# A change to a kernel

A Trainium2 kernel in Tile for eight cores. Each change is traced through the code before it is run; then its result is given, and at the end why.

## The inputs

From the reference program:

~~~python
kernel_name = 'mk_recurrent_d2_jaxref_r8_622134'
~~~

The reference program's inputs, by name, type and shape, before any split over the cores:

~~~text
L0_attn_x: bfloat16 [16, 256, 256]
L0_attn_nu_log: bfloat16 [32]
L0_attn_theta_log: bfloat16 [32]
L0_attn_B_re: bfloat16 [32, 256]
L0_attn_B_im: bfloat16 [32, 256]
L0_attn_C_re: bfloat16 [256, 32]
L0_attn_C_im: bfloat16 [256, 32]
L0_attn_D: bfloat16 [256]
L0_ffn_proj1: bfloat16 [1024, 256]
L0_ffn_proj1_bias: bfloat16 [1024]
L0_ffn_proj2: bfloat16 [256, 1024]
L0_ffn_proj2_bias: bfloat16 [256]
L0_ffn_gate_w: bfloat16 [256, 8]
L1_attn_Wq: bfloat16 [256, 3072]
L1_attn_Wkv_a: bfloat16 [256, 128]
L1_attn_kv_norm_w: bfloat16 [64]
L1_attn_Wkv_b: bfloat16 [64, 4096]
L1_attn_Wo: bfloat16 [2048, 256]
L1_ffn_base_w: bfloat16 [256, 256]
L1_ffn_base_b: bfloat16 [256]
L1_ffn_router_w: bfloat16 [8, 256]
L1_ffn_router_b: bfloat16 [8]
L1_ffn_lora_A: bfloat16 [8, 256, 16]
L1_ffn_lora_B: bfloat16 [8, 16, 256]
~~~

## The kernel

This version passes the check below.

~~~python
import ml_dtypes
import numpy as np
import concourse.bass as bass
import concourse.tile as tile
from concourse import mybir
from concourse.libnrt import PhysicalAddress
from concourse.replica_groups import get_dma_mask_from_physical, logical_to_physical_core_id
F32 = mybir.dt.float32
BF = mybir.dt.bfloat16
ACT = mybir.ActivationFunctionType
ALU = mybir.AluOpType
AX = mybir.AxisListType
MUL, ADD, SUB = ALU.mult, ALU.add, ALU.subtract
PI = float(np.pi)
SCALE = float(1.0 / np.sqrt(192.0))
MAGIC = 12582912.0
C1 = 6.28125
C2 = float(2 * np.pi - 6.28125)
CORES = ("core_a", "core_b", "hbm")
GROUP = [list(range(8))]
def input_shard_spec():
    return {
        "L0_attn_x": (CORES, None, None),
        "L1_attn_Wq": (None, CORES),
        "L1_attn_Wkv_b": (None, CORES),
        "L1_attn_Wo": (CORES, None),
    }
class _InOrder:
    def __init__(self, tc, engine):
        self.tc, self.engine, self.on = tc, engine, False
    def __getattr__(self, name):
        emit = getattr(self.engine, name)
        def call(*args, **kwargs):
            ins = emit(*args, **kwargs)
            if self.on:
                self.tc.keep_in_program_order(ins)
            return ins
        return call
def _consts():
    bf = ml_dtypes.bfloat16
    ident = np.eye(128, dtype=np.float32)
    src = np.array([0] * 32 + [1] * 32 + [0] * 32 + [1] * 32)
    dst = np.array([0] * 32 + [1] * 32 + [1] * 32 + [0] * 32)
    lane = np.arange(128) % 32
    dup = ((src[:, None] == dst[None, :]) & (lane[:, None] == lane[None, :])).astype(np.float32)
    one = np.zeros((128, 128), dtype=np.float32)
    one[0] = 1.0
    freqs = 1.0 / 10000.0 ** (np.arange(0, 64, 2, dtype=np.float32) / np.float32(64.0))
    t = np.arange(256, dtype=np.float32)
    ang = (t[:, None] * freqs[None, :].astype(np.float32)).astype(np.float64)
    cos, sin = np.cos(ang), np.sin(ang)
    cosT = np.concatenate([cos.T] * 4, axis=0)
    sinT = np.concatenate([sin.T, -sin.T] * 2, axis=0)
    first = np.concatenate([ident, dup, one], axis=1).astype(bf)
    trig = np.concatenate([cosT, sinT], axis=1).astype(bf)
    tok = np.stack([np.concatenate([cos, cos], 1), np.concatenate([sin, sin], 1)], axis=1)
    tok = tok.reshape(2, 128, 2, 64).transpose(1, 2, 0, 3).reshape(128, 256).astype(np.float32)
    return first, trig, tok
def kernel(tc, ins, outs):
    nc = tc.nc
    out = outs[0]
    first_np, trig_np, tok_np = _consts()
    first_d = nc.inline_tensor(first_np, name="cfirst")
    trig_d = nc.inline_tensor(trig_np, name="ctrig")
    tok_d = nc.inline_tensor(tok_np, name="ctok")
    V, S, G, T = (_InOrder(tc, e) for e in (nc.vector, nc.scalar, nc.gpsimd, nc.tensor))
    with (
        tc.tile_pool(name="w", bufs=1) as w,
        tc.tile_pool(name="wk", bufs=2) as wk,
        tc.tile_pool(name="ps", bufs=2, space=bass.MemoryType.PSUM) as ps,
    ):
        def sb(shape, dt, name):
            return w.tile(shape, dt, name=name)
        def pa(shape, dt=F32, name="pa"):
            return ps.tile(list(shape), dt, name=name, tag="a", bufs=4)
        def pS(shape, dt=F32, name="pS"):
            return ps.tile(list(shape), dt, name=name, tag="S", bufs=2)
        x = sb([128, 4, 256], BF, "x")
        xv = ins["L0_attn_x"][:].rearrange("b (t p) d -> p (b t) d", p=128)
        cb = sb([128, 384], BF, "cb")
        ident, dup, one = cb[:, 0:128], cb[:, 128:256], cb[:, 256:384]
        vec = sb([10, 128], BF, "vec")
        dummy = sb([128, 1], F32, "dummy")
        V.memset(dummy[:], 0.0)
        heat = sb([128, 512], BF, "heat")
        V.memset(heat[:], 0.0)
        ph = pS((128, 2, 512))
        def warm(n, pin=True):
            for i in range(n):
                ins = T.matmul(ph[:, i % 2, :], heat[:, 0:128], heat[:], start=True, stop=True)
                if pin:
                    tc.keep_in_program_order(ins)
        warm(7, False)
        vec2 = sb([2, 32], BF, "vec2")
        nc.sync.dma_start(x[:, 0:2], xv[:, 0:2])
        nc.scalar.dma_start(cb[:], first_d[:])
        nc.sync.dma_start(vec2[0:1, :], ins["L0_attn_theta_log"][:].unsqueeze(0))
        nc.scalar.dma_start(vec2[1:2, :], ins["L0_attn_nu_log"][:].unsqueeze(0))
        nc.sync.dma_start(x[:, 2:4], xv[:, 2:4])
        S.activation(dummy[:], dummy[:], ACT.Exp)
        p1 = sb([128, 8, 256], BF, "p1")
        nc.sync.dma_start(p1[:], ins["L0_ffn_proj1"][:].rearrange("(t p) e -> p t e", p=128))
        G.dma_start(vec[0:8, :], ins["L0_ffn_proj1_bias"][:].rearrange("(t p) -> t p", p=128))
        G.dma_start(vec[8:10, :], ins["L0_attn_D"][:].rearrange("(t p) -> t p", p=128))
        bb = sb([64, 256], BF, "bb")
        nc.scalar.dma_start(bb[0:32, :], ins["L0_attn_B_re"][:])
        nc.scalar.dma_start(bb[32:64, :], ins["L0_attn_B_im"][:])
        wqs = sb([128, 2, 384], BF, "wqs")
        nc.sync.dma_start(wqs[:], ins["L1_attn_Wq"][:].rearrange("(t p) e -> p t e", p=128))
        kvb = sb([64, 512], BF, "kvb")
        nc.sync.dma_start(kvb[:], ins["L1_attn_Wkv_b"][:])
        wos = sb([128, 2, 256], BF, "wos")
        nc.sync.dma_start(wos[:], ins["L1_attn_Wo"][:].rearrange("(h p) e -> p h e", p=128))
        p2 = sb([128, 2, 1024], BF, "p2")
        nc.sync.dma_start(p2[:], ins["L0_ffn_proj2"][:].rearrange("(t p) h -> p t h", p=128))
        cc = sb([128, 2, 64], BF, "cc")
        nc.sync.dma_start(cc[:, :, 0:32], ins["L0_attn_C_re"][:].rearrange("(t p) n -> p t n", p=128))
        nc.sync.dma_start(cc[:, :, 32:64], ins["L0_attn_C_im"][:].rearrange("(t p) n -> p t n", p=128))
        rows = sb([128, 520], BF, "rows")
        tt = sb([128, 256], F32, "tt")
        G.iota(tt[:], [[1, 256]], base=0, channel_multiplier=0, allow_small_or_imprecise_dtypes=True)
        G.memset(rows[:], 0.0)
        nc.sync.dma_start(rows[0:1, 0:256], ins["L0_ffn_proj2_bias"][:].unsqueeze(0))
        wkva = sb([128, 2, 128], BF, "wkva")
        nc.sync.dma_start(wkva[:], ins["L1_attn_Wkv_a"][:].rearrange("(t p) e -> p t e", p=128))
        tg = sb([128, 2, 256], BF, "tg")
        nc.sync.dma_start(tg[:].rearrange("p c t -> p (c t)"), trig_d[:])
        tok = sb([128, 2, 2, 64], F32, "tok")
        nc.sync.dma_start(tok[:].rearrange("p c t n -> p (c t n)"), tok_d[:])
        kvw = sb([128, 64], BF, "kvw")
        nc.sync.dma_start(kvw[:], ins["L1_attn_kv_norm_w"][:].partition_broadcast(128))
        bw = sb([128, 2, 256], BF, "bw")
        nc.sync.dma_start(bw[:], ins["L1_ffn_base_w"][:].rearrange("(t p) e -> p t e", p=128))
        rw = sb([8, 256], BF, "rw")
        nc.sync.dma_start(rw[:], ins["L1_ffn_router_w"][:])
        nc.sync.dma_start(rows[0:1, 256:512], ins["L1_ffn_base_b"][:].unsqueeze(0))
        nc.sync.dma_start(rows[0:1, 512:520], ins["L1_ffn_router_b"][:].unsqueeze(0))
        la = sb([128, 2, 8, 16], BF, "la")
        for k in range(2):
            nc.sync.dma_start(la[:, k], ins["L1_ffn_lora_A"][:, k * 128:(k + 1) * 128, :].rearrange("e p r -> p e r"))
        lb = sb([128, 256], BF, "lb")
        nc.sync.dma_start(lb[:], ins["L1_ffn_lora_B"][:].rearrange("e r d -> (e r) d"))
        nhalf = sb([128, 2], F32, "nhalf")
        V.memset(nhalf[:], -0.5)
        half = sb([128, 1], F32, "half")
        V.memset(half[:], 0.5)
        off = sb([128, 1], F32, "off")
        V.memset(off[0:64], 0.25)
        V.memset(off[64:128], 0.0)
        sgn = sb([128, 1], F32, "sgn")
        V.memset(sgn[0:96], 1.0)
        V.memset(sgn[96:128], -1.0)
        def transpose_batch(src, dst, nm):
            p = pa([128, 2, 256], BF, nm)
            for k in range(2):
                for i in range(2):
                    T.transpose(p[:, k, i * 128:(i + 1) * 128], src[:, i, k * 128:(k + 1) * 128], ident)
            V.tensor_copy(dst[:], p[:])
        xnT = [sb([128, 2, 256], BF, f"xnT{b}") for b in range(2)]
        p1T = sb([128, 2, 1024], BF, "p1T")
        vT = sb([128, 10], F32, "vT")
        tn = sb([128, 2], F32, "tn")
        vb = sb([128, 8], F32, "vb")
        sm = sb([128, 8], F32, "sm")
        rn = sb([128, 4], F32, "rn")
        trig1 = sb([128, 256], F32, "trig1")
        trig2 = sb([128, 256], F32, "trig2")
        trn = sb([128, 256], F32, "trn")
        rt = sb([128, 256], F32, "rt")
        bT = sb([128, 2, 128], BF, "bT")
        p2T = sb([128, 8, 256], BF, "p2T")
        ccx = sb([128, 2, 128], BF, "ccx")
        cT = sb([128, 256], BF, "cT")
        dD = sb([128, 2, 128], BF, "dD")
        pay = sb([128, 3, 256], BF, "pay")
        wt = sb([128, 8, 768], BF, "wt")
        wka = sb([128, 2, 128], BF, "wka")
        l0n = {}
        xns = [wk.tile([128, 2, 256], BF, name="xn") for b in range(2)]
        for b in range(2):
            l0n[b] = [wk.tile([128, 2, n], F32, name=nm) for nm, n in (("l0st", 6), ("l0mv", 2), ("l0rs", 1))]
        def l0_bn(b, i):
            V.bn_stats(l0n[b][0][:, i, :], x[:, 2 * b + i, :])
        def l0_aggr(b, i):
            V.bn_aggr(l0n[b][1][:, i, :], l0n[b][0][:, i, :])
        def l0_rstd(b):
            st, mv, rs = l0n[b]
            V.tensor_scalar(rs[:, :, 0], mv[:, :, 1], 1e-5, None, ADD)
            G.tensor_tensor(rs[:, :, 0], rs[:, :, 0], nhalf[:], ALU.pow)
        def l0_apply(b, i):
            st, mv, rs = l0n[b]
            V.tensor_scalar(xns[b][:, i, :], x[:, 2 * b + i, :], mv[:, i, 0:1], rs[:, i, 0:1], SUB, MUL)
        def l0_xt(b):
            transpose_batch(xns[b], xnT[b], "xnTp")
        def p1_transpose(k):
            p = pa((128, 1024), BF)
            for h in range(8):
                T.transpose(p[:, h * 128:(h + 1) * 128], p1[:, h, k * 128:(k + 1) * 128], ident)
            if k:
                V.tensor_copy(p1T[:, k, :], p[:])
            else:
                S.copy(p1T[:, k, :], p[:])
        def vec_columns():
            vp = pa((128, 10), BF)
            T.transpose(vp[:], vec[:], ident[0:10, 0:10])
            V.tensor_copy(vT[:], vp[:])
        def gelu_bias():
            V.scalar_tensor_tensor(vb[:], trig2[:, 0:8], 0.0, vT[:, 0:8], MUL, ADD)
        def phase_load():
            vr = sb([2, 4, 32], BF, "vr")
            V.tensor_copy(vr[:], vec2[:].unsqueeze(1).to_broadcast([2, 4, 32]))
            vp = pS((128, 2), BF)
            T.transpose(vp[:], vr[:].rearrange("p a n -> p (a n)"), ident[0:2, 0:2])
            V.tensor_copy(tn[:], vp[:])
            S.activation(sm[:, 3:4], tn[:, 0:1], ACT.Exp)
            S.activation(sm[:, 0:1], tn[:, 1:2], ACT.Exp)
        def phase_step(n):
            if n == 0:
                V.tensor_scalar(rn[:, 0:1], sm[:, 3:4], 1.0 / (2 * PI), None, MUL)
                V.tensor_scalar(sm[:, 1:2], sm[:, 0:1], 1.0, None, ADD)
                S.activation(sm[:, 2:3], sm[:, 1:2], ACT.Exp, scale=-1.0)
                S.activation(dummy[:], sm[:, 2:3], ACT.Sin)
            elif n == 1:
                V.tensor_scalar(rn[:, 1:2], rn[:, 0:1], MAGIC, MAGIC, ADD, SUB)
            elif n == 2:
                V.scalar_tensor_tensor(rn[:, 2:3], rn[:, 1:2], -C1, sm[:, 3:4], MUL, ADD)
            elif n == 3:
                V.scalar_tensor_tensor(rn[:, 3:4], rn[:, 1:2], -C2, rn[:, 2:3], MUL, ADD)
            elif n == 4:
                V.tensor_scalar(sm[:, 4:5], rn[:, 3:4], 1.0 / (2 * PI), None, MUL)
            elif n == 5:
                V.tensor_scalar(trig2[:], tt[:], sm[:, 4:5], off[:], MUL, ADD)
            elif n == 6:
                V.tensor_scalar(trn[:], trig2[:], MAGIC, MAGIC, ADD, SUB)
            else:
                V.tensor_tensor(trig2[:], trig2[:], trn[:], SUB)
                S.activation(trig2[:], trig2[:], ACT.Sin, scale=6.283185)
                S.activation(dummy[:], trig2[:, 0:1], ACT.Gelu)
        def decay_small():
            V.tensor_tensor(sm[:, 5:6], sm[:, 2:3], sm[:, 2:3], MUL)
            V.tensor_scalar(sm[:, 5:6], sm[:, 5:6], -1.0, 1.0, MUL, ADD)
            V.tensor_scalar(sm[:, 5:6], sm[:, 5:6], 0.0, None, ALU.max)
            G.tensor_tensor(sm[:, 5:6], sm[:, 5:6], half[:], ALU.pow)
            G.tensor_scalar(rt[:], tt[:], 0.0, sm[:, 2:3], MUL, ADD)
        def decay_big():
            V.tensor_tensor(sm[:, 6:7], sm[:, 5:6], sgn[:], MUL)
            V.tensor_scalar(trig1[:], trig2[:], sm[:, 6:7], None, MUL)
        def b_transpose():
            p = pa((128, 2, 64), BF)
            for k in range(2):
                T.transpose(p[:, k, :], bb[:, k * 128:(k + 1) * 128], ident[0:64, 0:64])
            V.tensor_copy(bT[:, :, 0:64], p[:])
            V.tensor_copy(bT[:, :, 64:96], p[:, :, 32:64])
            V.tensor_copy(bT[:, :, 96:128], p[:, :, 0:32])
        def p2_transpose(e):
            p = pa((128, 8, 128), BF)
            for h in range(8):
                T.transpose(p[:, h, :], p2[:, e, h * 128:(h + 1) * 128], ident)
            V.tensor_copy(p2T[:, :, e * 128:(e + 1) * 128], p[:])
        def c_transpose():
            G.tensor_copy(ccx[:, :, 0:32], cc[:, :, 0:32])
            G.tensor_scalar(ccx[:, :, 32:64], cc[:, :, 32:64], -1.0, None, MUL)
            G.tensor_scalar(ccx[:, :, 64:96], cc[:, :, 0:32], -1.0, None, MUL)
            G.tensor_scalar(ccx[:, :, 96:128], cc[:, :, 32:64], -1.0, None, MUL)
            p = pa((128, 256), BF)
            for k in range(2):
                T.transpose(p[:, k * 128:(k + 1) * 128], ccx[:, k, :], ident)
            V.tensor_scalar(cT[:], p[:], 0.5, None, MUL)
            for k in range(2):
                G.tensor_scalar(dD[:, k, :], ident, vT[:, 8 + k:9 + k], 0.5, MUL, MUL)
        fold = sb([128, 768], BF, "fold")
        def fold_weights():
            for k in range(2):
                G.tensor_copy(pay[:, 1, k * 128:(k + 1) * 128].rearrange("p (h j i) -> p h j i", h=2, j=2),
                              wqs[:, k, :].rearrange("p (h x) -> p h x", h=2)[:, :, 128:192].rearrange("p h (i j) -> p h j i", j=2))
            p = pa((128, 768), BF)
            for hh in range(2):
                for k in range(2):
                    T.transpose(p[:, hh * 256 + k * 128:hh * 256 + (k + 1) * 128], wqs[:, k, hh * 192:hh * 192 + 128], ident)
            for j in range(4):
                T.transpose(p[:, 512 + j * 64:576 + j * 64], kvb[:, j * 128:(j + 1) * 128], ident[0:64, 0:64])
            V.tensor_copy(fold[:], p[:])
        def fold_send():
            p = pa((128, 2, 256))
            for k in range(2):
                for hh in range(2):
                    T.matmul(p[:, 0, k * 128 + hh * 64:k * 128 + hh * 64 + 64], fold[:, hh * 256 + k * 128:hh * 256 + (k + 1) * 128],
                             fold[:, 512 + 2 * hh * 64:576 + 2 * hh * 64], start=True, stop=True)
            for hh in range(2):
                T.matmul(p[hh * 64:hh * 64 + 64, 1, :], fold[:, 576 + 2 * hh * 64:640 + 2 * hh * 64], wos[:, hh, :], start=True, stop=True)
            l0n["pay"] = p
        def pay_send():
            V.tensor_copy(pay[:, 0:3:2, :], l0n["pay"][:])
            with tc.collective(replica_groups=GROUP, shared_outs=[wt[:]], sems=1) as cx0:
                inc = cx0.remote_dma_broadcast_einops(wt[:], pay[:].rearrange("p a c -> p (a c)"), remote_sem=cx0.sems[0], repeat="R p f -> S p R f")
                cx0.wait_inc(cx0.sems[0], inc, acquire=[wt[:]])
        def l1_wka():
            G.tensor_scalar(kvw8[:], kvw[:], 8.0, None, MUL)
            G.tensor_copy(wka[:, :, 0:64], wkva[:, :, 0:64])
            G.tensor_copy(wka[:, :, 64:128].rearrange("p k (j i) -> p k j i", j=2), wkva[:, :, 64:128].rearrange("p k (i j) -> p k j i", j=2))
        def half_silu(fs):
            ts = [wk.tile([128, 256], F32, name="glt", bufs=4) for f in fs]
            us = [wk.tile([128, 256], F32, name="glu", bufs=6) for f in fs]
            for t, f in zip(ts, fs):
                S.activation(t[:], f, ACT.Tanh, scale=0.5)
            for t, u, f in zip(ts, us, fs):
                V.scalar_tensor_tensor(u[:], t[:], 1.0, f, ADD, MUL)
            return us
        x1 = sb([128, 4, 256], F32, "x1")
        every = [[sb([128, 8, 512], BF, "every0")], [sb([128, 8, 256], BF, f"every1{n}") for n in range(2)]]
        hTs, vvs, xmT, xlT, pps, xms = {}, {}, {}, {}, {}, {}
        def l0_hidden(b, h2):
            if h2 == 0:
                hTs[b] = wk.tile([128, 8, 256], BF, name="hT")
            hT = hTs[b]
            p = pa((128, 2, 256))
            for j in range(2):
                h = 2 * h2 + j
                for k in range(2):
                    T.matmul(p[:, j, :], p1T[:, k, h * 128:(h + 1) * 128], xnT[b][:, k, :], start=k == 0, stop=k == 1)
            for j in range(2):
                h = 2 * h2 + j
                S.activation(hT[:, h, :], p[:, j, :], ACT.Gelu, bias=vb[:, h:h + 1])
        def l0_scan(b):
            pu = pS((128, 2, 512))
            for k in range(2):
                T.matmul(pu[:, 0, 0:256], bT[:, k, :], xnT[b][:, k, :], start=k == 0, stop=k == 1)
            uu = wk.tile([128, 256], BF, name="uu")
            V.tensor_tensor(uu[:], pu[:, 0, 0:256], trig1[:], MUL)
            pps[b] = (pu, uu)
        def l0_scan2(b):
            pu, uu = pps[b]
            T.matmul(pu[:, 1, 0:256], dup, uu[:], start=True, stop=True)
            gg = wk.tile([128, 256], F32, name="gg")
            V.tensor_tensor_scan(gg[:], rt[:], pu[:, 1, 0:256], 0.0, MUL, ADD)
            vv = wk.tile([128, 256], BF, name="vv")
            l0n["gg", b] = gg
            vvs[b] = vv
        def l0_scan3(b):
            V.tensor_tensor(vvs[b][:], l0n["gg", b][:], trig2[:], MUL)
        def l0_out(b, j):
            pps[b, j] = pa((128, 512))
            pp, hT, vv = pps[b, j], hTs[b], vvs[b]
            ts = slice(j * 128, (j + 1) * 128)
            f = pp[:, 0:256]
            y = pp[:, 256:512]
            T.matmul(f, one, rows[:, 0:256], start=True, stop=False)
            for h in range(8):
                T.matmul(f, hT[:, h, ts], p2T[:, h, :], start=False, stop=h == 7)
            T.matmul(y, vv[:, ts], cT[:], start=True, stop=False)
            for k in range(2):
                T.matmul(y[:, k * 128:(k + 1) * 128], xnT[b][:, k, ts], dD[:, k, :], start=False, stop=k == 1)
        def l0_tail(b):
            xms[b] = [wk.tile([128, 2, 256], BF, name="xm"), wk.tile([128, 2, 256], F32, name="xf"), wk.tile([128, 2, 256], BF, name="xl"),
                      wk.tile([128, 2, 6], F32, name="l1st"), wk.tile([128, 2, 2], F32, name="l1mv"), wk.tile([128, 2, 2], F32, name="l1rs"),
                      [wk.tile([128, 256], F32, name="glu", bufs=6) for j in range(2)]]
        def tail_step(b, *steps):
            xm, xf, xl, st, mv, rs, us = xms[b]
            for n, j in steps:
                i = 2 * b + j
                u, f, y = us[j], pps[b, j][:, 0:256], pps[b, j][:, 256:512]
                if n == 9:
                    l0n["t", j] = wk.tile([128, 256], F32, name="glt", bufs=4)
                    S.activation(l0n["t", j][:], f, ACT.Tanh, scale=0.5)
                elif n == 0:
                    t = l0n["t", j]
                    V.scalar_tensor_tensor(u[:], t[:], 1.0, f, ADD, MUL)
                elif n == 1:
                    V.tensor_tensor(u[:], u[:], y, MUL)
                elif n == 2:
                    V.tensor_tensor(x1[:, i, :], u[:], x[:, i, :], ADD)
                elif n == 3:
                    V.bn_stats(st[:, j, :], x1[:, i, :])
                elif n == 4:
                    V.bn_aggr(mv[:, j, :], st[:, j, :])
                elif n == 5:
                    V.tensor_scalar(rs[:, j, 0:1], mv[:, j, 1:2], 1e-5, None, ADD)
                    G.tensor_tensor(rs[:, j, 0:1], rs[:, j, 0:1], nhalf[:, 0:1], ALU.pow)
                elif n == 6:
                    V.tensor_scalar(xm[:, j, :], x1[:, i, :], mv[:, j, 0:1], rs[:, j, 0:1], SUB, MUL)
                elif n == 7:
                    V.tensor_scalar(rs[:, :, 0], mv[:, :, 1], 1e-5, None, ADD)
                    G.tensor_tensor(rs[:, :, 0], rs[:, :, 0], nhalf[:], ALU.pow)
                else:
                    V.scalar_tensor_tensor(rs[:, j, 1:2], mv[:, j, 0:1], -1.0, rs[:, j, 0:1], MUL, MUL)
        def l0_xl(b):
            xm, xf, xl, st, mv, rs, us = xms[b]
            for j in range(2):
                i = 2 * b + j
                if b:
                    V.tensor_scalar(xf[:, j, :], x1[:, i, :], rs[:, j, 0:1], rs[:, j, 1:2], MUL, ADD)
                else:
                    S.activation(xf[:, j, :], x1[:, i, :], ACT.Identity, bias=rs[:, j, 1:2], scale=rs[:, j, 0:1])
                G.tensor_tensor(xl[:, j, :], xf[:, j, :], xm[:, j, :], SUB)
            xlT[b] = xl
        def l0_xmt(b):
            xmT[b] = sb([128, 2, 256], BF, f"xmT{b}")
            transpose_batch(xms[b][0], xmT[b], "xmTp")
        def l1_weights():
            p = pa((128, 2, 264), BF)
            for k in range(2):
                for o in range(2):
                    T.transpose(p[:, k, o * 128:(o + 1) * 128], bw[:, o, k * 128:(k + 1) * 128], ident)
                T.transpose(p[:, k, 256:264], rw[:, k * 128:(k + 1) * 128], ident[0:8, 0:8])
            V.tensor_copy(bwT[:], p[:])
        bwT = sb([128, 2, 264], BF, "bwT")
        res = sb([128, 4, 256], BF, "res")
        c1 = sb([128, 4, 65], BF, "c1")
        V.memset(c1[:, :, 64:65], 1.0)
        ctxT = [sb([128, 8, 256], BF, f"ctxT{b}") for b in range(2)]
        rcs = sb([128, 2, 2, 16], F32, "rcs")
        kvw8 = sb([128, 64], BF, "kvw8")
        onec = sb([128, 1], BF, "onec")
        V.memset(onec[:], 1.0)
        mid = sb([128, 512], BF, "mid")
        kTs, kcs = {}, {}
        def l1_kv(b):
            xT = xmT[b]
            pk = pS((128, 2, 128)) if b == 0 else pa((128, 2, 128))
            for i in range(2):
                for k in range(2):
                    T.matmul(pk[:, i, :], xT[:, k, i * 128:(i + 1) * 128], wka[:, k, :], start=k == 0, stop=k == 1)
            sq = wk.tile([128, 64], F32, name="sq")
            ss = wk.tile([128, 2], F32, name="ss")
            for i in range(2):
                S.activation(sq[:], pk[:, i, 0:64], ACT.Square, accum_out=ss[:, i:i + 1])
            G.tensor_scalar(ss[:], ss[:], 64.0 * 1.1920928955078125e-07, None, ADD)
            G.tensor_tensor(ss[:], ss[:], nhalf[:], ALU.pow)
            kcs[b] = (pk, ss, wk.tile([128, 2, 160], BF, name="kr"))
        def l1_kr(b):
            pk, ss, kr = kcs[b]
            m1 = wk.tile([128, 2, 64], F32, name="m1")
            m2 = wk.tile([128, 2, 64], F32, name="m2")
            V.tensor_tensor(m1[:], pk[:, :, 64:128], tok[:, 0], MUL)
            V.tensor_tensor(m2[:], pk[:, :, 64:128], tok[:, 1], MUL)
            lo, hi = slice(0, 32), slice(32, 64)
            def rep(a, n):
                return a.unsqueeze(2).to_broadcast([128, 2, n, 32])
            G.tensor_tensor(kr[:].rearrange("p i (n c) -> p i n c", c=32)[:, :, 0:5:2], rep(m1[:, :, lo], 3), rep(m2[:, :, hi], 3), SUB)
            G.tensor_tensor(kr[:].rearrange("p i (n c) -> p i n c", c=32)[:, :, 1:4:2], rep(m1[:, :, hi], 2), rep(m2[:, :, lo], 2), ADD)
        def l1_c(b):
            pk, ss, kr = kcs[b]
            for i in range(2):
                V.scalar_tensor_tensor(c1[:, 2 * b + i, 0:64], pk[:, i, 0:64], ss[:, i:i + 1], kvw8[:], MUL, MUL)
        def l1_kt(b):
            kr = kcs[b][2]
            pkT = pa((128, 2, 256), BF)
            kT = wk.tile([128, 3, 256], BF, name="kT")
            for s in range(2):
                for i in range(2):
                    T.transpose(pkT[:, s, i * 128:(i + 1) * 128], kr[:, i, s * 32:s * 32 + 128], ident)
            (V.tensor_copy if b else S.copy)(kT[:, 1:3], pkT[:])
            pcT = pa((128, 256), BF)
            for i in range(2):
                c = c1[:, 2 * b + i, 0:64]
                for e in range(2):
                    T.transpose(pcT[e * 64:e * 64 + 64, i * 128:(i + 1) * 128], c, ident)
            S.copy(kT[:, 0], pcT[:])
            kTs[b] = kT
        qs, Ps, cxs = {}, {}, {}
        def l1_q(b, hf, g2, t2=None, late=False):
            xT = xmT[b]
            if g2 == 0:
                qs[b, hf] = wk.tile([128, 3, 4, 256], BF, name="q", bufs=3)
            q = qs[b, hf]
            pr = pa((128, 2, 256))
            for j in range(2):
                r = hf * 4 + g2 * 2 + j
                for k in range(2):
                    T.matmul(pr[:, j, :], wt[:, r, 256 + k * 128:384 + k * 128], xT[:, k, :], start=k == 0, stop=k == 1)
            pq = pa((128, 2, 256))
            for j in range(2):
                r = hf * 4 + g2 * 2 + j
                for k in range(2):
                    T.matmul(pq[:, j, :], wt[:, r, k * 128:128 + k * 128], xT[:, k, :], start=k == 0, stop=k == 1)
            gs = slice(g2 * 2, g2 * 2 + 2)
            rS = wk.tile([128, 2, 256], BF, name="rS", bufs=4)
            S.copy(rS[:], pr[:])
            if late or g2:
                S.copy(q[:, 0, gs, :], pq[:])
            else:
                V.tensor_copy(q[:, 0, gs, :], pq[:])
            def rope():
                (t2 or G).tensor_tensor(q[:, 2, gs, :], rS[:], tg[:, 1].unsqueeze(1).to_broadcast([128, 2, 256]), MUL)
                V.tensor_tensor(q[:, 1, gs, :], rS[:], tg[:, 0].unsqueeze(1).to_broadcast([128, 2, 256]), MUL)
            if late:
                return rope
            rope()
        def pexp(pt):
            P = wk.tile([128, 2, 512], BF, name="P", tag="P", bufs=8)
            S.activation(P[:], pt[:], ACT.Exp, scale=SCALE)
            return P
        def l1_s(b, hf, g2, late=False):
            q, kT = qs[b, hf], kTs[b]
            st = pS((128, 2, 512))
            na = 2 if g2 < 2 else 4
            for s in range(3):
                for e in range(2):
                    es = slice(e * 64, e * 64 + 64)
                    if g2 < 2:
                        T.matmul(st[:, e, :], kT[es, s, 0:128], q[es, s, 2 * g2:2 * g2 + 2, :].rearrange("p a t -> p (a t)"), start=s == 0, stop=s == 2)
                    else:
                        T.matmul(st[:, e, :].rearrange("p (a t) -> p a t", a=4), kT[es, s, 128:256], q[es, s, :, 128:256], start=s == 0, stop=s == 2)
            def rest():
                P = pexp(st)
                d = P[:].rearrange("p e (a t) -> p e a t", a=na)[:, :, :, 0:128]
                G.affine_select(d, d, [[0, 2], [0, na], [1, 128]], ALU.is_ge, 0.0, base=0, channel_multiplier=-1)
                Ps[b, hf, g2] = P
            if late:
                return rest
            rest()
        def l1_ctx(b, hf, qt):
            if (hf, qt) == (0, 0):
                cxs[b] = wk.tile([128, 2, 16, 64], BF, name="cx")
            cx = cxs[b]
            for g2 in range(2):
                P = Ps[b, hf, g2][:].rearrange("p e (a t) -> p e a t", a=2)
                P1v = Ps[b, hf, 2][:].rearrange("p e (a t) -> p e a t", a=4)
                po = pa((128, 4, 65))
                for j in range(2):
                    for e in range(2):
                        o = po[:, 2 * j + e, :]
                        T.matmul(o, P[:, e, j, qt * 128:(qt + 1) * 128], c1[:, 2 * b, :], start=True, stop=qt == 0)
                        if qt:
                            T.matmul(o, P1v[:, e, 2 * g2 + j, :], c1[:, 2 * b + 1, :], start=False, stop=True)
                h0 = hf * 8 + g2 * 4
                rc = rcs[:, b, qt, h0:h0 + 4].unsqueeze(2)
                V.reciprocal(rc, po[:, :, 64:65])
                V.tensor_tensor(cx[:, qt, h0:h0 + 4, :], po[:, :, 0:64], rc.to_broadcast([128, 4, 64]), MUL)
        def l1_ct(b, hf, qt):
            cx = cxs[b]
            pt = pa((128, 4, 128), BF)
            for j in range(4):
                T.transpose(pt[:, j, :], cx[:, qt, hf * 8 + 2 * j:hf * 8 + 2 * j + 2, :].rearrange("p h c -> p (h c)"), ident)
            (S.copy if b and (hf, qt) != (1, 1) else V.tensor_copy)(ctxT[b][:, hf * 4:hf * 4 + 4, qt * 128:(qt + 1) * 128], pt[:])
        gts, uus = {}, {}
        def l1_gates(b):
            xlt = wk.tile([128, 2, 256], BF, name="xlt")
            transpose_batch(xlT[b], xlt, "xlTp")
            gts[b] = xlt
        def l1_gates2(b):
            xT, xlt = xmT[b], gts[b]
            plog = pa((128, 2, 8))
            for i in range(2):
                ts = slice(i * 128, (i + 1) * 128)
                T.matmul(plog[:, i, :], one, rows[:, 512:520], start=True, stop=False)
                for k in range(2):
                    T.matmul(plog[:, i, :], xT[:, k, ts], bwT[:, k, 256:264], start=False, stop=False)
                    T.matmul(plog[:, i, :], xlt[:, k, ts], bwT[:, k, 256:264], start=False, stop=k == 1)
            lg = wk.tile([128, 2, 8], F32, name="lg")
            V.tensor_copy(lg[:], plog[:])
            t8 = wk.tile([128, 2, 8], F32, name="t8")
            sel = wk.tile([128, 2, 8], F32, name="sel")
            ex = wk.tile([128, 2, 8], F32, name="ex")
            for i in range(2):
                V.max(t8[:, i, :], lg[:, i, :])
            V.tensor_tensor(ex[:], lg[:], t8[:, :, 0:1].to_broadcast([128, 2, 8]), SUB)
            S.activation(ex[:], ex[:], ACT.Exp)
            V.memset(t8[:, :, 2:8], -3.0e38)
            for i in range(2):
                V.match_replace(sel[:, i, :], t8[:, i, :], lg[:, i, :], 3.0e38)
            V.tensor_scalar(sel[:], sel[:], 3.0e38, None, ALU.is_equal)
            V.tensor_tensor(ex[:], ex[:], sel[:], MUL)
            gs = wk.tile([128, 2], F32, name="gs")
            V.tensor_reduce(gs[:], ex[:], AX.X, ADD)
            V.reciprocal(gs[:], gs[:])
            gate = wk.tile([128, 2, 8, 16], BF, name="gate")
            for i in range(2):
                V.tensor_scalar(gate[:, i], ex[:, i, :].unsqueeze(2).to_broadcast([128, 8, 16]), gs[:, i:i + 1], 2.0, MUL, MUL)
            gts[b] = gate
        def l1_gates3(b):
            xT, gate = xmT[b], gts[b]
            pgx = pa((128, 2, 256))
            for i in range(2):
                T.matmul(pgx[:, 0, i * 128:(i + 1) * 128], gate[:, i].rearrange("p e r -> p (e r)"), ident, start=True, stop=True)
            for k in range(2):
                T.matmul(pgx[:, 1, :], la[:, k].rearrange("p e r -> p (e r)"), xT[:, k, :], start=k == 0, stop=k == 1)
            gx = wk.tile([128, 256], F32, name="gx")
            S.copy(gx[:], pgx[:, 0, :])
            V.tensor_tensor(mid[:, b * 256:(b + 1) * 256], pgx[:, 1, :], gx[:], MUL)
        def l1_gate_path(b):
            pf = pa((128, 2, 256))
            for j in range(2):
                f = pf[:, j, :]
                ts = slice((2 * b + j) * 128, (2 * b + j + 1) * 128)
                T.matmul(f, one, rows[:, 256:512], start=True, stop=False)
                for k in range(2):
                    T.matmul(f, xmT[b][:, k, j * 128:(j + 1) * 128], bwT[:, k, 0:256], start=False, stop=False)
                T.matmul(f, mid[:, ts], lb[:], start=False, stop=True)
            uus[b] = half_silu([pf[:, j, :] for j in range(2)])
        def l1_z(b, j, lo, hi):
            for h in range(lo, hi):
                T.matmul(pzs[b, j][:], ctxT[b][:, h, j * 128:(j + 1) * 128], wt[:, h, 512:768], start=h == 0, stop=h == 7)
        def l1_res(b, j):
            i = 2 * b + j
            v = wk.tile([128, 256], F32, name="glv", bufs=2)
            V.scalar_tensor_tensor(v[:], uus[b][j][:], 0.5, pzs[b, j][:], MUL, MUL)
            V.tensor_tensor(res[:, i, :], v[:], x1[:, i, :], ADD)
        def l1_finish(b, j, alloc=pa):
            pzs[b, j] = alloc((128, 256))
            l1_z(b, j, 0, 8)
            l1_res(b, j)
        pzs = {}
        ov = out[:].rearrange("(r b) (t p) d -> b r t p d", b=2, p=128)
        def routes(arm):
            chip = arm.logical - arm.logical % 8
            phys = [logical_to_physical_core_id(chip + r, arm.node_id_4, trn_type="TRN2") for r in range(8)]
            masks = [get_dma_mask_from_physical(p, phys[0]) for p in phys]
            return PhysicalAddress.from_phys(phys[0], node_id=arm.node_id_4), masks
        def send(cx, parts):
            for arm in tc.SwitchCoreId([mybir.EngineType.Pool, mybir.EngineType.SP], n=512):
                root, masks = routes(arm)
                r = arm.logical % 8
                for sem, dst, b, lo, hi in parts:
                    cx.remote_dma(dst[:, r], res[:, 2 * b + lo:2 * b + hi].rearrange("p t d -> p (t d)"), remote_sem=cx.sems[sem],
                                  pid=root.pnc, routing_id=root.rid, dma_engine_mask=masks[r])
                if r == 0:
                    for sem, dst, b, lo, hi in parts:
                        cx.wait_inc(cx.sems[sem], sum(m.bit_count() for m in masks), acquire=[dst[:]])
                    for sem, dst, b, lo, hi in parts:
                        store(dst, b, lo, hi)
        def store(src, b, lo, hi):
            for t in range(lo, hi):
                for rh in range(2):
                    nc.sync.dma_start(ov[b, rh * 4:rh * 4 + 4, t].rearrange("r p d -> p r d"),
                                      src[:, rh * 4:rh * 4 + 4, (t - lo) * 256:(t - lo + 1) * 256])
        def unsafe_sums(src):
            mn = wk.tile([128, 2], F32, name="mn")
            ok = wk.tile([128, 2], BF, name="ok")
            V.tensor_reduce(mn[:, 0:1], src, AX.X, ALU.min)
            V.tensor_reduce(mn[:, 1:2], src, AX.X, ALU.max)
            V.tensor_scalar(mn[:, 0:1], mn[:, 0:1], 1e-30, None, ALU.is_gt)
            V.scalar_tensor_tensor(ok[:, 0:1], mn[:, 1:2], 1e20, mn[:, 0:1], ALU.is_lt, MUL)
            return ok
        def unsafe_flag(ok):
            pf = pa((1, 1))
            T.matmul(pf[:], ok[:, 0:1], onec[:], start=True, stop=True)
            flag = wk.tile([1, 1], mybir.dt.int32, name="flag")
            V.tensor_scalar(flag[:], pf[:], 128.0, None, ALU.is_lt)
            return flag
        def load_flag(flag):
            loads, vals = nc.values_load_multi_w_load_instructions(
                flag[:], min_val=0, max_val=1, skip_runtime_bounds_check_because="a comparison wrote 0 or 1")
            for ld in loads:
                tc.keep_in_program_order(ld)
            return vals[0]
        def safe_attention(b):
            kT, xT = kTs[b], xmT[b]
            with tc.For_i(0, 8, 1) as r:
                rr = bass.ds(r, 1)
                p = pS((128, 2, 256))
                for k in range(2):
                    T.matmul(p[:, 0, :], wt[:, rr, 256 + k * 128:384 + k * 128].rearrange("p a c -> p (a c)"), xT[:, k, :], start=k == 0, stop=k == 1)
                for k in range(2):
                    T.matmul(p[:, 1, :], wt[:, rr, k * 128:128 + k * 128].rearrange("p a c -> p (a c)"), xT[:, k, :], start=k == 0, stop=k == 1)
                rS = wk.tile([128, 256], BF, name="rSs", bufs=1)
                q = wk.tile([128, 3, 256], BF, name="qsafe", bufs=1)
                V.tensor_copy(rS[:], p[:, 0, :])
                V.tensor_copy(q[:, 0, :], p[:, 1, :])
                for s in range(2):
                    V.tensor_tensor(q[:, 1 + s, :], rS[:], tg[:, s], MUL)
                cx = wk.tile([128, 2, 2, 64], BF, name="cxs", bufs=1)
                for qt in range(2):
                    nk = 128 * (qt + 1)
                    for e in range(2):
                        es = slice(e * 64, e * 64 + 64)
                        p = pS((128, 256))
                        for s in range(3):
                            T.matmul(p[:, 0:nk], q[es, s, qt * 128:(qt + 1) * 128], kT[es, s, 0:nk], start=s == 0, stop=s == 2)
                        sc = wk.tile([128, 256], F32, name="sc", bufs=1)
                        V.tensor_copy(sc[:, 0:nk], p[:, 0:nk])
                        dg = sc[:, nk - 128:nk]
                        G.affine_select(dg, dg, [[-1, 128]], ALU.is_ge, -3.0e38, base=0, channel_multiplier=1)
                        mx = wk.tile([128, 1], F32, name="mx", bufs=1)
                        V.tensor_reduce(mx[:], sc[:, 0:nk], AX.X, ALU.max)
                        V.tensor_scalar(sc[:, 0:nk], sc[:, 0:nk], mx[:], None, SUB)
                        P = wk.tile([128, 256], BF, name="Ps", bufs=1)
                        S.activation(P[:, 0:nk], sc[:, 0:nk], ACT.Exp, scale=SCALE)
                        pt = pS((128, 256), BF)
                        for kb in range(qt + 1):
                            T.transpose(pt[:, kb * 128:(kb + 1) * 128], P[:, kb * 128:(kb + 1) * 128], ident)
                        PT = wk.tile([128, 256], BF, name="PT", bufs=1)
                        V.tensor_copy(PT[:, 0:nk], pt[:, 0:nk])
                        po = pS((128, 65))
                        for kb in range(qt + 1):
                            T.matmul(po[:], PT[:, kb * 128:(kb + 1) * 128], c1[:, 2 * b + kb, :], start=kb == 0, stop=kb == qt)
                        V.reciprocal(mx[:], po[:, 64:65])
                        V.tensor_scalar(cx[:, qt, e, :], po[:, 0:64], mx[:], None, MUL)
                    pt = pS((128, 128), BF)
                    T.transpose(pt[:], cx[:, qt].rearrange("p e c -> p (e c)"), ident)
                    V.tensor_copy(ctxT[b][:, rr, qt * 128:(qt + 1) * 128], pt[:].unsqueeze(1))
            for j in range(2):
                l1_finish(b, j, pS)
        def guarded(bad, b):
            with tc.If(load_flag(bad)):
                state = T.on, G.on, S.on, V.on
                T.on = G.on = S.on = V.on = False
                safe_attention(b)
                T.on, G.on, S.on, V.on = state
        V.on = G.on = True
        l0_bn(0, 0)
        l0_bn(0, 1)
        l0_aggr(0, 0)
        l0_aggr(0, 1)
        l0_rstd(0)
        phase_load()
        warm(3)
        l0_bn(1, 0)
        phase_step(0)
        l0_bn(1, 1)
        phase_step(1)
        l0_apply(0, 0)
        phase_step(2)
        l0_apply(0, 1)
        phase_step(3)
        l0_aggr(1, 0)
        phase_step(4)
        l0_aggr(1, 1)
        phase_step(5)
        l0_rstd(1)
        phase_step(6)
        l0_xt(0)
        phase_step(7)
        p1_transpose(0)
        p1_transpose(1)
        vec_columns()
        gelu_bias()
        l0_apply(1, 0)
        l0_apply(1, 1)
        l0_hidden(0, 0)
        b_transpose()
        decay_small()
        l0_hidden(0, 1)
        fold_weights()
        l0_xt(1)
        decay_big()
        l0_scan(0)
        l0_hidden(0, 2)
        p2_transpose(0)
        l0_scan2(0)
        l0_hidden(0, 3)
        p2_transpose(1)
        l0_scan3(0)
        T.on = True
        l0_hidden(1, 0)
        c_transpose()
        fold_send()
        pay_send()
        l0_scan(1)
        l0_out(0, 0)
        l0_scan2(1)
        l0_hidden(1, 1)
        l0_tail(0)
        tail_step(0, (9, 0), (0, 0), (1, 0))
        l0_scan3(1)
        l0_out(0, 1)
        tail_step(0, (2, 0))
        l0_hidden(1, 2)
        l0_hidden(1, 3)
        tail_step(0, (9, 1), (0, 1), (3, 0), (1, 1), (4, 0), (2, 1), (5, 0), (3, 1), (4, 1), (5, 1), (6, 0), (6, 1), (8, 0), (8, 1))
        l1_wka()
        l0_out(1, 0)
        l0_out(1, 1)
        l0_tail(1)
        S.on = True
        tail_step(1, (9, 0))
        S.activation(dummy[:], l0n["t", 0][:, 0:1], ACT.Exp)
        tail_step(1, (9, 1), (0, 0))
        l0_xmt(0)
        l0_xl(0)
        tail_step(1, (1, 0), (0, 1), (2, 0))
        l1_kv(0)
        tail_step(1, (1, 1))
        l1_kr(0)
        rope = [l1_q(0, 0, 0, t2=V, late=True)]
        tail_step(1, (3, 0), (2, 1))
        l1_c(0)
        tail_step(1, (4, 0), (3, 1))
        rope.append(l1_q(0, 0, 1, late=True))
        rope[0]()
        tail_step(1, (4, 1), (7, 0))
        rope[1]()
        rope.append(l1_q(0, 1, 0, late=True))
        tail_step(1, (6, 0), (6, 1), (8, 0), (8, 1))
        l1_kt(0)
        rope.append(l1_q(0, 1, 1, t2=V, late=True))
        rope[2]()
        l1_s(0, 0, 0)
        l0_xmt(1)
        rope[3]()
        rest = l1_s(0, 0, 1, late=True)
        l1_kv(1)
        l1_kr(1)
        rest()
        l1_c(1)
        l1_s(0, 0, 2)
        l1_q(1, 0, 0, t2=V)
        l1_s(0, 1, 0)
        V.on = False
        l1_weights()
        l1_q(1, 0, 1)
        l1_s(0, 1, 1)
        l1_ctx(0, 0, 0)
        l1_s(0, 1, 2)
        l1_ctx(0, 0, 1)
        l1_kt(1)
        l1_q(1, 1, 0)
        l1_gates(0)
        l1_s(1, 0, 0)
        l1_gates2(0)
        l1_ct(0, 0, 0)
        l0_xl(1)
        l1_ct(0, 0, 1)
        l1_q(1, 1, 1)
        l1_s(1, 0, 1)
        l1_ctx(0, 1, 0)
        l1_ctx(0, 1, 1)
        l1_gates3(0)
        l1_gates(1)
        l1_s(1, 0, 2)
        with tc.collective(replica_groups=GROUP, shared_outs=[e[:] for b in range(2) for e in every[b]], sems=3) as cx1:
            l1_ct(0, 1, 0)
            l1_ct(0, 1, 1)
            l1_gate_path(0)
            ok = unsafe_sums(rcs[:, 0].rearrange("p q h -> p (q h)"))
            l1_gates2(1)
            l1_s(1, 1, 2)
            bad = unsafe_flag(ok)
            l1_finish(0, 0)
            l1_ctx(1, 0, 0)
            l1_s(1, 1, 0)
            l1_s(1, 1, 1)
            l1_finish(0, 1)
            guarded(bad, 0)
            send(cx1, [(0, every[0][0], 0, 0, 2)])
            l1_ctx(1, 0, 1)
            l1_gates3(1)
            l1_ctx(1, 1, 0)
            l1_ct(1, 0, 0)
            l1_ctx(1, 1, 1)
            l1_ct(1, 0, 1)
            l1_gate_path(1)
            for j in range(2):
                pzs[1, j] = pS((128, 256))
                l1_z(1, j, 0, 4)
            V.on = True
            l1_ct(1, 1, 0)
            l1_ct(1, 1, 1)
            ok = unsafe_sums(rcs[:, 1].rearrange("p q h -> p (q h)"))
            l1_z(1, 0, 4, 8)
            l1_res(1, 0)
            bad = unsafe_flag(ok)
            l1_z(1, 1, 4, 8)
            l1_res(1, 1)
            guarded(bad, 1)
            send(cx1, [(1 + n, every[1][n], 1, n, n + 1) for n in range(2)])
~~~

## The check

Each version is built for the chip and then run in the instruction-level simulator with its race detector on. The run must end, and the outputs must be finite and agree with the reference within bounds. A version can fail by a data race, a semaphore race, a deadlock, NaN or inf, wrong values, a read of memory that it has not written, or a refusal by the build. The simulator fills memory that was never written with NaN and refuses most reads of bytes that still belong to an earlier tile. Tile gives a tile its slot at its first write; tiles of one tag take their slots in the order in which the code first writes them, while other ready work may be reordered; a deadlock over slots is found when the kernel is built. The race detector takes semaphore waits and drains, with what follows from them, as order. Queue order serves between TensorE's matmuls and transposes, except in the row-tile case below; on another engine it does not order a compute instruction's write after an earlier compute instruction's read, whatever the distance. It also counts as data races, when nothing orders them, two engines on one PSUM bank and 32-partition quadrant, reads included; two matmuls from different row tiles of one tiling mode into one bank and quadrant; and two Pool instructions in which different Q7 cores both read or both write the same 16 partitions, the cores being counted from each operand's start partition. A wait on an engine's compute instruction covers its earlier compute instructions. Most reads of SBUF or PSUM bytes last written under another tensor's name are refused, padding included.

## Change 1, to the kernel above

~~~diff
--- before.py
+++ after.py
@@ -527,9 +527,9 @@
                 rc = rcs[:, b, qt, h0:h0 + 4].unsqueeze(2)
                 V.reciprocal(rc, po[:, :, 64:65])
                 V.tensor_tensor(cx[:, qt, h0:h0 + 4, :], po[:, :, 0:64], rc.to_broadcast([128, 4, 64]), MUL)
-        def l1_ct(b, hf, qt):
+        def l1_ct(b, hf, qt, alloc=pa):
             cx = cxs[b]
-            pt = pa((128, 4, 128), BF)
+            pt = alloc((128, 4, 128), BF)
             for j in range(4):
                 T.transpose(pt[:, j, :], cx[:, qt, hf * 8 + 2 * j:hf * 8 + 2 * j + 2, :].rearrange("p h c -> p (h c)"), ident)
             (S.copy if b and (hf, qt) != (1, 1) else V.tensor_copy)(ctxT[b][:, hf * 4:hf * 4 + 4, qt * 128:(qt + 1) * 128], pt[:])
@@ -625,18 +625,19 @@
                     nc.sync.dma_start(ov[b, rh * 4:rh * 4 + 4, t].rearrange("r p d -> p r d"),
                                       src[:, rh * 4:rh * 4 + 4, (t - lo) * 256:(t - lo + 1) * 256])
         def unsafe_sums(src):
-            mn = wk.tile([128, 2], F32, name="mn")
-            ok = wk.tile([128, 2], BF, name="ok")
-            V.tensor_reduce(mn[:, 0:1], src, AX.X, ALU.min)
-            V.tensor_reduce(mn[:, 1:2], src, AX.X, ALU.max)
-            V.tensor_scalar(mn[:, 0:1], mn[:, 0:1], 1e-30, None, ALU.is_gt)
-            V.scalar_tensor_tensor(ok[:, 0:1], mn[:, 1:2], 1e20, mn[:, 0:1], ALU.is_lt, MUL)
+            hi = wk.tile([128, 32], F32, name="hi")
+            ok = wk.tile([128, 32], BF, name="ok")
+            G.tensor_scalar(hi[:], src, 1e20, None, ALU.is_lt)
+            G.tensor_scalar(ok[:], src, 1e-30, None, ALU.is_gt)
+            G.tensor_tensor(ok[:], ok[:], hi[:], MUL)
             return ok
         def unsafe_flag(ok):
-            pf = pa((1, 1))
-            T.matmul(pf[:], ok[:, 0:1], onec[:], start=True, stop=True)
+            pf = pa((1, 32))
+            T.matmul(pf[:], onec[:], ok[:], start=True, stop=True)
+            n = wk.tile([1, 1], F32, name="nok")
             flag = wk.tile([1, 1], mybir.dt.int32, name="flag")
-            V.tensor_scalar(flag[:], pf[:], 128.0, None, ALU.is_lt)
+            V.tensor_reduce(n[:], pf[:], AX.X, ADD)
+            V.tensor_scalar(flag[:], n[:], 4096.0, None, ALU.is_lt)
             return flag
         def load_flag(flag):
             loads, vals = nc.values_load_multi_w_load_instructions(
@@ -645,10 +646,11 @@
                 tc.keep_in_program_order(ld)
             return vals[0]
         def safe_attention(b):
+            alloc = pa if b else pS
             kT, xT = kTs[b], xmT[b]
             with tc.For_i(0, 8, 1) as r:
                 rr = bass.ds(r, 1)
-                p = pS((128, 2, 256))
+                p = alloc((128, 2, 256))
                 for k in range(2):
                     T.matmul(p[:, 0, :], wt[:, rr, 256 + k * 128:384 + k * 128].rearrange("p a c -> p (a c)"), xT[:, k, :], start=k == 0, stop=k == 1)
                 for k in range(2):
@@ -659,12 +661,12 @@
                 V.tensor_copy(q[:, 0, :], p[:, 1, :])
                 for s in range(2):
                     V.tensor_tensor(q[:, 1 + s, :], rS[:], tg[:, s], MUL)
-                cx = wk.tile([128, 2, 2, 64], BF, name="cxs", bufs=1)
+                cx = cxs[b][:].rearrange("p q (r e) c -> p q r e c", e=2)
                 for qt in range(2):
                     nk = 128 * (qt + 1)
                     for e in range(2):
                         es = slice(e * 64, e * 64 + 64)
-                        p = pS((128, 256))
+                        p = alloc((128, 256))
                         for s in range(3):
                             T.matmul(p[:, 0:nk], q[es, s, qt * 128:(qt + 1) * 128], kT[es, s, 0:nk], start=s == 0, stop=s == 2)
                         sc = wk.tile([128, 256], F32, name="sc", bufs=1)
@@ -676,21 +678,24 @@
                         V.tensor_scalar(sc[:, 0:nk], sc[:, 0:nk], mx[:], None, SUB)
                         P = wk.tile([128, 256], BF, name="Ps", bufs=1)
                         S.activation(P[:, 0:nk], sc[:, 0:nk], ACT.Exp, scale=SCALE)
-                        pt = pS((128, 256), BF)
+                        pt = alloc((128, 256), BF)
                         for kb in range(qt + 1):
                             T.transpose(pt[:, kb * 128:(kb + 1) * 128], P[:, kb * 128:(kb + 1) * 128], ident)
                         PT = wk.tile([128, 256], BF, name="PT", bufs=1)
                         V.tensor_copy(PT[:, 0:nk], pt[:, 0:nk])
-                        po = pS((128, 65))
+                        po = alloc((128, 65))
                         for kb in range(qt + 1):
                             T.matmul(po[:], PT[:, kb * 128:(kb + 1) * 128], c1[:, 2 * b + kb, :], start=kb == 0, stop=kb == qt)
                         V.reciprocal(mx[:], po[:, 64:65])
-                        V.tensor_scalar(cx[:, qt, e, :], po[:, 0:64], mx[:], None, MUL)
-                    pt = pS((128, 128), BF)
-                    T.transpose(pt[:], cx[:, qt].rearrange("p e c -> p (e c)"), ident)
-                    V.tensor_copy(ctxT[b][:, rr, qt * 128:(qt + 1) * 128], pt[:].unsqueeze(1))
+                        V.tensor_scalar(cx[:, qt, rr, e, :].rearrange("p a c -> p (a c)"), po[:, 0:64], mx[:], None, MUL)
+            for hf in range(2 - b):
+                for qt in range(2):
+                    l1_ct(b, hf, qt, alloc)
             for j in range(2):
-                l1_finish(b, j, pS)
+                if b:
+                    l1_z(b, j, 0, 4)
+                else:
+                    l1_finish(b, j, alloc)
         def guarded(bad, b):
             with tc.If(load_flag(bad)):
                 state = T.on, G.on, S.on, V.on
@@ -838,19 +843,18 @@
             l1_ctx(1, 1, 0)
             l1_ct(1, 0, 0)
             l1_ctx(1, 1, 1)
+            ok = unsafe_sums(rcs[:, 1].rearrange("p q h -> p (q h)"))
             l1_ct(1, 0, 1)
             l1_gate_path(1)
+            bad = unsafe_flag(ok)
             for j in range(2):
                 pzs[1, j] = pS((128, 256))
                 l1_z(1, j, 0, 4)
+            guarded(bad, 1)
             V.on = True
             l1_ct(1, 1, 0)
             l1_ct(1, 1, 1)
-            ok = unsafe_sums(rcs[:, 1].rearrange("p q h -> p (q h)"))
-            l1_z(1, 0, 4, 8)
-            l1_res(1, 0)
-            bad = unsafe_flag(ok)
-            l1_z(1, 1, 4, 8)
-            l1_res(1, 1)
-            guarded(bad, 1)
-            send(cx1, [(1 + n, every[1][n], 1, n, n + 1) for n in range(2)])
+            for j in range(2):
+                l1_z(1, j, 4, 8)
+                l1_res(1, j)
+                send(cx1, [(1 + j, every[1][j], 1, j, j + 1)])
~~~

### Trace

1. Hunks in order.
 - `l1_ct` gains `alloc=pa`, so its PSUM tile may come from tag "a" (4 slots) or "S" (2 slots).
 - `unsafe_sums` moves to `G`: tags "hi" [128,32] F32 and "ok" [128,32] BF; "mn" goes.
 - `unsafe_flag` uses a [1,32] PSUM row, a reduce into "nok", and threshold 4096.
 - `safe_attention` allocates from `pa` for b=1 and `pS` for b=0. It writes heads into `cxs[b]` through `cx[:, qt, rr, e, :]`; tag "cxs" goes.
 - After its loop it calls `l1_ct` for `range(2 - b)` and then `l1_z(b, j, 0, 4)` or `l1_finish`.
 - In the tail, the batch 1 test and `guarded(bad, 1)` move ahead of the second half, and the send splits into two.

2. `l1_ct` alone. The default is `pa`, so ordinary calls are unchanged. With `pS`, `(128, 4, 128)` BF is 1024 bytes, inside one 2 KiB bank. This closes at once.

3. `unsafe_sums`. Source `rcs[:, b]` is [2,16] per partition, flattened to 32 contiguous F32, and `hi` and `ok` are [128,32]. All operands are in SBUF, so the rule that GpSimd cannot touch PSUM is kept. `G.tensor_tensor(ok[:], ok[:], hi[:], MUL)` mixes BF and F32 into BF, the same dtype mix as `xl` from `xf` and `xm`. Every operand starts at partition 0, so core k sees partitions 16k to 16k+15 in all three instructions. The read of `ok` follows a write by the same core, and Tile adds the wait. Values are 0 or 1, exact in bf16. The Trainium skill does not say that Pool refuses `is_lt` or `is_gt` in a tensor_scalar, so a small doubt remains there.

4. Is `rcs` fully written before the Pool read? For b=0, l1_ctx(0,0,0), (0,0,1), (0,1,0) and (0,1,1) precede it; each writes h0 = hf*8+g2*4, four heads, for g2 0 and 1, hence 16 per qt. For b=1, the four calls end with `l1_ctx(1, 1, 1)`, and the new `unsafe_sums` line comes directly after. All 32 columns exist.

5. `unsafe_flag`. `T.matmul(pf[:], onec[:], ok[:], ...)` has lhsT [128,1] and rhs [128,32], giving [1,32]: each column is a count up to 128. `V.tensor_reduce(n[:], pf[:], AX.X, ADD)` sums 32 columns into F32, at most 32*128 = 4096, exact. A single bad value gives 4095 < 4096 and flag 1; a NaN compares false and also counts as bad. The engine reading PSUM is VectorE with one PSUM input, which is legal. `onec` is set by `V.memset(onec[:], 1.0)` under its own name. Apart from a NaN, old and new conditions agree.

6. SBUF growth. Removed: "cxs" 512 bytes and two "mn" of 8. Added: two "hi" of 128, "ok" from 4 to 64 bytes twice, two "nok" of 4. The net is negative.

7. Indexing in the loop. `cxs[b]` is [128,2,16,64]; `"p q (r e) c -> p q r e c"` with e=2 puts head 2r+e at r, e. `l1_ctx` stores head hf*8 + g2*4 + 2j + e while r = hf*4 + g2*2 + j, so 2r+e matches. With `rr` a one-long slice, `cx[:, qt, rr, e, :]` is [128,1,64] with steps 128 and 1. Can `"p a c -> p (a c)"` merge it? The length-1 `a` imposes no step; the `wt[:, rr, ...]` operand has a = 1 with step 768 over 128 columns and is merged likewise. First trip r=0 writes heads 0,1; r=4 writes 8,9; r=7 writes 14,15, ending at 16. No overrun. `po[:, 0:64]` has the matching [128,64].

8. Loop PSUM for b=1. Tag "S" has two slots, both holding `pzs[1, 0]` and `pzs[1, 1]`, which stay live across the If. Would the safe path wait for "S" for ever? `alloc = pa if b else pS` sends all its tiles, `l1_ct` included, to "a". All outside "a" tiles before the If, such as the `l1_ct` tiles, `l1_gate_path` `pf` and the flag `pf`, have their readers written before `guarded`, and none needs anything from inside it. Per trip the tiles are p, then (p, pt, po) four times, each dead soon after; four slots suffice. For b=0, tag "S" holds no tile needed later: the l1_s(1,1,0) and (1,1,1) tiles are consumed by `pexp`. No cycle over slots.

9. `pzs[1, j]` accumulation. Before the If, h=0..3 with `start=h == 0`. If not taken, h=4..7 add with `stop=h == 7`: the bits of columns 0..255 remain set, and no other matmul enters that bank. If taken, `l1_z(b, j, 0, 4)` begins with start again, on the chip clearing the bank's bits and overwriting, so there the later four add to fresh sums. Each pS tile spans two banks of its own, so one group does not clear another's bits. On the chip both paths give the full sum of eight.

10. Which ctxT halves feed them? With b=1, `range(2 - b)` is hf=0, so ctxT[1][:, 0:4] is rebuilt from the rewritten cx for both qt. The second half is made after the If by `l1_ct(1, 1, 0)` and `l1_ct(1, 1, 1)`, reading cx 8..15 whichever path wrote it. For b=0, hf runs 0 and 1, then `l1_finish` redoes all eight. No byte of ctxT is read unwritten.

11. Is the order of cx guarded? The loop writes cx on VectorE after earlier transposes read it (l1_ct(1,0,*)); Tile tracks these accesses, and the loop's back edge is a full barrier. `cxs` tag "cx" has two slots and two tiles, so batch 1 does not displace batch 0.

12. Pinned order. TensorE: flag matmul, `l1_z` 0..3, flag load, If. The flag matmul waits on Pool, which waits on the batch 1 reciprocals; those depend on earlier l1_ctx matmuls. Pool's previous item is `send(cx1, [(0, ...)])`; on core r=0 a wait for semaphore 0 there may stand ahead of the new Pool work. The seven others raise it from their own batch 0 sends, which need nothing further from core 0. Core 0 raises it itself first in its arm. It costs time, not progress.

13. Two sends. Send j uses semaphore 1+j, `every[1][j]` and `res[:, 2+j:3+j]`; each semaphore has one group of eight senders and one wait with the full mask count. The first send reads res row 2 while `l1_res(1, 1)` writes row 3: different bytes. Core 0 waits on semaphore 1 before its own second send, but the others' first sends do not depend on that. `store` reads `dst` after `acquire=[dst[:]]`. Row t runs n..n+1 and `(t - lo)` is 0, so columns 0..255 of [128,8,256] are right.

14. `V.on = True` now comes after the If; inside, flags are saved and restored, so V returns False and is then set. `uus[1]` and x1 were made before the If, and `l1_res` reads them. Nothing is missing.

15. Weighing. No certain fault was found. The riskiest new access is the pair of half-finished `pzs[1, j]` sums held across the If while its body needs PSUM; `alloc = pa if b else pS` and, on the chip, the restart through `start=h == 0` close it. Remaining doubts are the Pool comparison ops and how the builder takes a third SwitchCoreId block, whose code is not printed. A pass is forecast.

Verdict before the run: it passes the check (chance of passing: 80 in 100).

### Result

The version passed the check.

## Why change 1 passed

A near version deadlocked:

~~~text
concourse.bass_interp.DeadlockException: Deadlock detected!
Tile pS_2286 (needed by I-2274, BassTileLoopBlock from kernel.py::650) is waiting for a slot of tag 'S' of pool 'ps' (bufs=2); all of that tag's slots are held by pS_2256, pS_2261.
If the tiles on a line above must be live at the same time, raise bufs= for their tag or give some of them another tag.
Core 0 deadlocked waiting for tile slot pS_2286 (space=PSUM, bytes=524288, tag=Some("S_ps_101")) in instruction I-2274
Core 0, ins I-2390, InstMatmult from kernel.py::34 deadlocked waiting for instruction I-2318, InstTensorScalarPtr from kernel.py::34 to complete in instruction I-2390
[cut]
~~~

From that version to this one:

~~~diff
--- before.py
+++ after.py
@@ -647,8 +647,9 @@
             return vals[0]
         def safe_attention(b):
+            alloc = pa if b else pS
             kT, xT = kTs[b], xmT[b]
             with tc.For_i(0, 8, 1) as r:
                 rr = bass.ds(r, 1)
-                p = pS((128, 2, 256))
+                p = alloc((128, 2, 256))
                 for k in range(2):
                     T.matmul(p[:, 0, :], wt[:, rr, 256 + k * 128:384 + k * 128].rearrange("p a c -> p (a c)"), xT[:, k, :], start=k == 0, stop=k == 1)
@@ -666,5 +667,5 @@
                     for e in range(2):
                         es = slice(e * 64, e * 64 + 64)
-                        p = pS((128, 256))
+                        p = alloc((128, 256))
                         for s in range(3):
                             T.matmul(p[:, 0:nk], q[es, s, qt * 128:(qt + 1) * 128], kT[es, s, 0:nk], start=s == 0, stop=s == 2)
@@ -678,10 +679,10 @@
                         P = wk.tile([128, 256], BF, name="Ps", bufs=1)
                         S.activation(P[:, 0:nk], sc[:, 0:nk], ACT.Exp, scale=SCALE)
-                        pt = pS((128, 256), BF)
+                        pt = alloc((128, 256), BF)
                         for kb in range(qt + 1):
                             T.transpose(pt[:, kb * 128:(kb + 1) * 128], P[:, kb * 128:(kb + 1) * 128], ident)
                         PT = wk.tile([128, 256], BF, name="PT", bufs=1)
                         V.tensor_copy(PT[:, 0:nk], pt[:, 0:nk])
-                        po = pS((128, 65))
+                        po = alloc((128, 65))
                         for kb in range(qt + 1):
                             T.matmul(po[:], PT[:, kb * 128:(kb + 1) * 128], c1[:, 2 * b + kb, :], start=kb == 0, stop=kb == qt)
@@ -690,10 +691,10 @@
             for hf in range(2 - b):
                 for qt in range(2):
-                    l1_ct(b, hf, qt, pS)
+                    l1_ct(b, hf, qt, alloc)
             for j in range(2):
                 if b:
                     l1_z(b, j, 0, 4)
                 else:
-                    l1_finish(b, j, pS)
+                    l1_finish(b, j, alloc)
         def guarded(bad, b):
             with tc.If(load_flag(bad)):
~~~

The change moves `guarded(bad, 1)` between the two halves of the batch 1 sums. Both `pzs[1, j] = pS((128, 256))` tiles are written by `l1_z(1, j, 0, 4)` before the If and last read by `l1_res(1, j)` after it. Tag "S" has `bufs=2`, so both slots are held across the If.

`alloc = pa if b else pS` keeps this legal: in batch 1 every PSUM tile that the safe path allocates, those of `l1_ct` included, goes to tag "a", whose earlier tiles have all their readers before the If.

The near version took `pS` there. Its message says `pS_2286`, needed by the loop block I-2274, waits for tag 'S' while `pS_2256` and `pS_2261` hold every slot. These holders are the two `pzs` tiles, the last two tiles of tag "S" that the code writes before the loop. The arm's own `l1_z(b, j, 0, 4)` writes them too, and their last reads, after the If, depend on it, while Tile schedules the block as a unit, so the slots could not come free. The rule is the message's: when all of its tag's slots are held, a tile waits until one of them is released.

The kernel before change 1 also used `pS` in the safe path. There `l1_z(1, j, 4, 8)` and `l1_res(1, j)` for both j preceded `guarded(bad, 1)`, so the slots were already free.

On the chip a taken If restarts the sums with `start=h == 0`. Whether the check took that arm is not shown.

The trace in hindsight. The forecast was right. Step 8 decided it: two live "S" slots, the `alloc` line, and "a" tiles with no reader past the If. Step 9 closed the split accumulation for an If that is not taken.

Step 12 is false in "a wait for semaphore 0 there may stand ahead of the new Pool work": `wait_inc` executes nothing by default and holds no engine, inside a Switch arm too. Step 13 is false in "Core 0 waits on semaphore 1 before its own second send" for the same reason; core 0's later accesses of the acquired `every[1][0]`, its stores, wait for that count.

The counts 4096, 32 and 1024 bytes recompute. The pass settles the two doubts of step 15 for build and simulator: the Pool comparisons and the third `SwitchCoreId` block. Neither is settled for the chip.

To carry over. When a conditional block is moved between the first write and last read of a PSUM tile, count the slots of each tag held across it and check that the tiles allocated inside the block use a tag with slots that can come free.
